# A change to a kernel

A Trainium2 kernel in raw Bass. Each change is traced through the code before it is run; then its result is given, and at the end why.

## The inputs

From the reference program:

~~~python
kernel_name = 'mk_perceiver_d1_seqx_r8_c9bd00'
~~~

The reference program's inputs, by name, type and shape:

~~~text
x: float32 [16, 32, 512]
ctx_4096: float32 [16, 512, 512]
L0_xattn_Wq: float32 [512, 512]
L0_xattn_Wk: float32 [512, 128]
L0_xattn_Wv: float32 [512, 128]
L0_xattn_Wo: float32 [512, 512]
L0_attn_Wq: float32 [512, 512]
L0_attn_Wk: float32 [512, 128]
L0_attn_Wv: float32 [512, 128]
L0_attn_Wo: float32 [512, 512]
L0_ffn_weight_q3: int8 [8192, 12]
L0_ffn_weight_norm: float32 [8192, 1]
L0_ffn_bias: float32 [512]
~~~

## The kernel

This version passes the check below. Parts that the changes do not touch are left out, as marked.

~~~python
from contextlib import ExitStack
import numpy as np
import concourse.bass as bass
from concourse import mybir
from concourse.alu_op_type import AluOpType as ALU
F32 = mybir.dt.float32
F32R = mybir.dt.float32r
BF16 = mybir.dt.bfloat16
I32 = mybir.dt.int32
U8 = mybir.dt.uint8
ACT = mybir.ActivationFunctionType
AX = mybir.AxisListType.X
P = 128
B, S, D, KEYS = 16, 32, 512, 512
HEADS, G, HD = 32, 8, 16
R = HEADS // G
KV = G * HD
C = D // P
KT = KEYS // P
TOK = B * S
TILES = TOK // P
BPT = P // S
GS = 32
SCALE = float(HD) ** -0.5
EPS = 1e-5
MASKED = -1e30
NGRP = D * TILES // GS
NTRIP = NGRP * GS // 8
CHUNKED = ("residual1", "queries", "keys_values")
STEPS = [(step, c) for step in ("residual1", "normalise1", "transpose1", "queries", "keys_values", "heads_to_columns",
# ... lines 31 to 33 left out
SPLIT_AT = {(14, 1): 0, (14, 2): 1, (14, 4): 2, (14, 5): 3, (14, 6): 4, (14, 7): 5}
EARLY = {(14, 3): [(0, 0)], (14, 5): [(1, 0)], (14, 7): [(2, 0)], (15, 0): [(3, 0), (4, 0)],
# ... lines 36 to 40 left out
LATE = [(0, 3), (1, 3), (2, 3), (3, 3), (6, 2), (7, 2), (8, 2), (4, 3), (9, 2), (10, 2), (5, 3), (11, 2), (12, 2),
# ... lines 42 to 45 left out
K_PART = (0, 0, 0, 1, 1, 2)
Q_PART = (0, 1, 2, 0, 1, 0)
SLOTS = len(K_PART)
STACK = SLOTS * HD
HALF = G // 2
MROWS = 3 * HALF
ROWS = STACK + MROWS
VW = HD + 1
TILE = 32
def constants():
# ... lines 56 to 59 left out
    rope = np.tile(rope, (P // S, 1, 1)).astype(np.float32)
# ... lines 61 to 71 left out
def perceiver(nc, x_d, ctx_d, xwq_d, xwk_d, xwv_d, xwo_d, swq_d, swk_d, swv_d, swo_d, q3_d, norm_d, bias_d,
# ... lines 73 to 75 left out
    with ExitStack() as ctx:
        def sb(name, shape, dt=F32):
            return ctx.enter_context(nc.sbuf_tensor(name, shape, dt))
        def sem(name):
            return ctx.enter_context(nc.semaphore(name))
        ident = sb("ident_sb", [P, P])
        ident_h = sb("ident_h", [P, P], BF16)
# ... lines 83 to 91 left out
        cx = sb("cx", [P, 2, KT, D])
        cT_h = sb("cT_h", [P, C, KEYS], F32R)
        cT_l = sb("cT_l", [P, C, KEYS], F32R)
        kparts = sb("kparts", [P, 2, 3, KEYS], BF16)
        kres = sb("kres", [P, KEYS])
        vT = sb("vT", [P, KEYS])
# ... lines 98 to 100 left out
        zeros = sb("zeros", [P, KEYS], BF16)
        negmax = sb("negmax", [P, 2, G])
        maxres = sb("maxres", [P, 2, HALF])
        mparts = sb("mparts", [P, 2, 3, HALF], BF16)
        rden = sb("rden", [P, 2, G])
        o_raw = sb("o_raw", [P, 2, P])
        o_sb = sb("o_sb", [P, 2, G, HD])
        oT = sb("oT", [P, TILES, R, P])
# ... lines 109 to 159 left out
        def bank(name):
            return ctx.enter_context(nc.psum_tensor(name, [P, 512], F32))
        b_t = bank("b_t")
        b_x = bank("b_x")
        b_k = bank("b_k")
        b_v = bank("b_v")
        b_s = bank("b_s")
        b_c = [bank(f"b_c{i}") for i in range(2)]
        b_d = bank("b_d")
        b_y = (b_t, b_s)
        bank_x, bank_y = (b_k, b_t, b_c[0], b_x), (b_v, b_s, b_c[1], b_d)
        names = """wkv_loaded consts_loaded ident_loaded x_loaded xwq_loaded sel_loaded packed_loaded
            wkv_high wkv_split identh_ready ones_ready ctx_transposed ctx_high ctx_low k_summed v_chunk k_high k_res
            k_mid k_low vT_ready v_transposed v_ready s_ready max_ready mpart_high mpart_res mpart_mid mpart_ready
            m_transposed mrows_ready st_ready exp_ready pv_ready oraw_ready oraw_transposed rden_ready o_ready o_transposed oT_ready
            ln1_step ln1_var ln1_std xh_ready xh_transposed xhT_ready q_summed q_high q_res q_mid q_low
            wq_ordered zeros_ready unpack_step unpacked w_scaled w_step w_ready w_transposed wT_high wT_ready swq_high swq_ready swkv_high swkv_ready pv_zero weights_loaded swkv_loaded swq_loaded tail_weights_loaded
            wo_summed x1_ready xn_transposed xnT_high xnT_ready
            sq_summed sq_turned q_rot_ready skv_summed sk_turned v2_ready k_rot_ready q_transposed q2T_ready spread_ready
            v_spread vbd_ready k_transposed k2T_ready kbd_ready ss_summed smax_ready ss_shifted p2_ready ssum_ready rsum_ready
# ... lines 180 to 182 left out
        (wkv_loaded, consts_loaded, ident_loaded, x_loaded, xwq_loaded, sel_loaded, packed_loaded,
         wkv_high, wkv_split, identh_ready, ones_ready, ctx_transposed, ctx_high, ctx_low, k_summed, v_chunk, k_high, k_res,
         k_mid, k_low, vT_ready, v_transposed, v_ready, s_ready, max_ready, mpart_high, mpart_res, mpart_mid, mpart_ready,
         m_transposed, mrows_ready, st_ready, exp_ready, pv_ready, oraw_ready, oraw_transposed, rden_ready, o_ready, o_transposed, oT_ready,
         ln1_step, ln1_var, ln1_std, xh_ready, xh_transposed, xhT_ready, q_summed, q_high, q_res, q_mid, q_low,
         wq_ordered, zeros_ready, unpack_step, unpacked, w_scaled, w_step, w_ready, w_transposed, wT_high, wT_ready, swq_high, swq_ready, swkv_high, swkv_ready, pv_zero, weights_loaded, swkv_loaded, swq_loaded, tail_weights_loaded,
         wo_summed, x1_ready, xn_transposed, xnT_high, xnT_ready,
         sq_summed, sq_turned, q_rot_ready, skv_summed, sk_turned, v2_ready, k_rot_ready, q_transposed, q2T_ready, spread_ready,
         v_spread, vbd_ready, k_transposed, k2T_ready, kbd_ready, ss_summed, smax_ready, ss_shifted, p2_ready, ssum_ready, rsum_ready,
# ... lines 192 to 195 left out
        ctx_loaded = [sem(f"ctx_loaded{i}") for i in range(2)]
        kstack_loaded = [sem(f"kstack_loaded{i}") for i in range(4)]
        qstack_loaded = [sem(f"qstack_loaded{i}") for i in range(4)]
        FIRST, LAST, TRIPS = -2, B + 1, 3
        def slots(eng, slot, start, after=None):
            for n in range(FIRST, start):
                slot(n, 0)
                if after is not None:
                    after(n)
            with eng.Fori(0, TRIPS) as trip:
                for n in range(start, start + 4):
                    slot(n, trip)
            for n in range(start + 4 * TRIPS, LAST + 1):
                slot(n, 0)
        def looped(trip):
            return not isinstance(trip, int)
        def live(m, trip):
            return looped(trip) or 0 <= m < B
        def wait(eng, semaphore, per, m, extra, trip):
            base = per * m + extra
            if looped(trip):
                assert base >= 0
                eng.wait_ge(semaphore, 4 * per * trip + base)
            elif base > 0:
                eng.wait_ge(semaphore, base)
        def wait_ring(eng, semaphores, m, trip, dmas=1):
            ring = len(semaphores)
            base = 16 * dmas * (m // ring + 1)
            if looped(trip):
                eng.wait_ge(semaphores[m % ring], 16 * dmas * (4 // ring) * trip + base)
            elif m >= 0:
                eng.wait_ge(semaphores[m % ring], base)
        def splits_keys(n, g, trip):
            if not looped(trip) and (n, g) in ((-1, 7), (0, 0)):
                return g == 7
            return g == 0 and live(n + 1, trip)
        def count(eng, semaphore, value):
            if value > 0:
                eng.wait_ge(semaphore, value)
# ... lines 235 to 242 left out
        def early(n, g, steps):
            for number, t in EARLY.get((n, g), ()):
                take(number, t, steps)
        def late(steps):
            for number, t in LATE:
                take(number, t, steps)
        block = ctx.enter_context(nc.Block())
        @block.sync
        def _(sp):
            def load_ctx(m, trip):
                sp.dma_start(cx[:, m % 2], ctx_d[4 * trip + m].rearrange("(p a) d -> p a d", a=KT)).then_inc(ctx_loaded[m % 2], 16)
            def stack_keys(m, part):
                for s in range(SLOTS):
                    if K_PART[s] == part:
                        sp.dma_start(kstack[HD * s:HD * s + HD, m % 4], kparts[:, m % 2, part]).then_inc(kstack_loaded[m % 4], 16)
# ... lines 258 to 274 left out
            def slot(n, trip):
                if not looped(trip):
                    load_weights(n)
                m = n + 1
                if looped(trip):
                    through, passed, transposed, split = (
                        sp.snap(step * trip + base) for step, base in
                        ((4 * G, max(1, G * (n - 2))), (4 * G, G * (n - 1)), (4 * C, C * m + C), (4, m + 1)))
                else:
                    through, passed, transposed, split = max(1, G * (n - 2)), G * (n - 1), C * m + C, m + 1
                if live(m, trip):
                    if looped(trip) or n >= 1:
                        sp.wait_ge(st_ready, through)
                    if not looped(trip) and m in (2, 3):
                        sp.wait_ge(unpacked, 1)
                    for part, done in enumerate((k_high, k_mid, k_low)):
                        sp.wait_ge(done, split)
                        stack_keys(m, part)
                        if part == 1 and live(n + 3, trip):
                            sp.wait_ge(ctx_transposed, transposed)
                            load_ctx(n + 3, trip)
                if live(n + 2, trip) and (looped(trip) or n >= 0):
                    if looped(trip) or n > 1:
                        sp.wait_ge(st_ready, passed)
                    stack_queries(n + 2, trip)
# ... lines 300 to 324 left out
        @block.gpsimd
        def _(pool):
            nc.gpsimd.memset(vaug[:, :, :, :, HD:VW], 1.0).then_inc(ones_ready, 1)
            nc.gpsimd.memset(zeros[:], 0.0).then_inc(zeros_ready, 1)
            pool.wait_ge(zeros_ready, 1)
            def key_parts(m, trip):
                wait(pool, k_res, 1, m, 1, trip)
                wait_ring(pool, kstack_loaded, m - 2, trip, SLOTS)
# ... lines 333 to 346 left out
            def slot(n, trip):
                if live(n - 1, trip):
                    max_parts(n - 1, 1, trip)
                if splits_keys(n, 0, trip):
                    key_parts(n + 1, trip)
                if live(n, trip):
                    max_parts(n, 0, trip)
                for g in range(G):
                    early(n, g, steps)
# ... lines 356 to 394 left out
        def _(act):
# ... lines 396 to 402 left out
            def key_high(m, trip):
                wait(act, k_summed, 1, m, 1, trip)
                wait_ring(act, kstack_loaded, m - 2, trip, SLOTS)
                nc.scalar.activation(kparts[:, m % 2, 0], b_k[:], ACT.Copy).then_inc(k_high, 1)
            def max_rows(m, half, trip):
                wait(act, m_transposed, 2, m, half + 1, trip)
                nc.scalar.activation(qstack[STACK:ROWS, m % 4, HALF * half:HALF * half + HALF],
                                     b_x[STACK:ROWS, 0:P // 2].bitcast(BF16).unsqueeze(1).to_broadcast([MROWS, HALF, P]),
                                     ACT.Copy).then_inc(mrows_ready, 1)
            def slot(n, trip):
                for g in range(G):
                    if splits_keys(n, g, trip):
                        key_high(n + 1 + g // 7, trip)
                    if g == 1 and live(n + 1, trip):
                        m = n + 1
                        wait(act, v_chunk, C, m, C, trip)
                        wait(act, v_transposed, 1, m, 0, trip)
                        nc.scalar.activation(vT[:], b_v[:], ACT.Copy).then_inc(vT_ready, 1)
                    if g % 2 == 0 and live(n + 2, trip):
                        m, c = n + 2, g // 2
                        wait(act, ctx_transposed, C, m, c + 1, trip)
                        wait(act, v_chunk, C, m - 1, c + 1, trip)
                        nc.scalar.activation(cT_h[:, c], b_t[:], ACT.Copy).then_inc(ctx_high, 1)
                        if not looped(trip):
                            head(n, g)
                    if g == 2 and live(n - 1, trip):
                        max_rows(n - 1, 1, trip)
                    if live(n - 1, trip):
                        m = n - 1
                        wait(act, st_ready, G, m, g + 1, trip)
                        wait(act, pv_ready, 2, m - 1, g // HALF + 1, trip)
                        nc.scalar.activation(pT[:, g], b_c[g % 2][:].rearrange("p (a n) -> p a n", a=KT),
                                             ACT.Exp, scale=SCALE).then_inc(exp_ready, 1)
                    if g == 2 and live(n - 2, trip):
                        m = n - 2
                        wait(act, pv_ready, 2, m, 2, trip)
                        wait(act, oraw_transposed, 1, m, 0, trip)
                        nc.scalar.activation(o_raw[:], b_d[:, 0:2 * P].rearrange("p (h n) -> p h n", h=2), ACT.Copy).then_inc(oraw_ready, 1)
                    if g == 7 and live(n, trip):
                        max_rows(n, 0, trip)
                    if (n, g) == (-1, 7):
                        for c in range(C):
                            act.wait_ge(w_transposed, c + 1)
                            nc.scalar.activation(wT_h[:, c], b_y[c % 2][:], ACT.Copy).then_inc(wT_high, 1)
                    if (n, g) in SPLIT_AT:
                        split_weights(SPLIT_AT[n, g])
                    early(n, g, steps)
# ... lines 450 to 490 left out
            def head(n, g):
                if (n, g) == (-2, 4):
                    act.wait_ge(ln1_var, 1)
                    nc.scalar.activation(rstd[:], mv[:, :, 1], ACT.Sqrt).then_inc(ln1_std, 1)
                if (n, g) == (-2, 6):
                    act.wait_ge(xwq_loaded, 16)
                    for c in (2, 3):
                        nc.scalar.activation(wq_dg[:, c].rearrange("p r (d g) -> p r d g", g=G),
                                             xwq[:, c].rearrange("p (g r d) -> p r d g", g=G, r=R), ACT.Copy).then_inc(wq_ordered, 1)
                    for t in range(TILES):
                        act.wait_ge(xh_transposed, t + 1)
                        nc.scalar.activation(xhT[:, :, P * t:P * t + P], (b_x, b_s, *b_c)[t][:].rearrange("p (c n) -> p c n", c=C),
                                             ACT.Copy).then_inc(xhT_ready, 1)
                if n == -1:
                    for r in (g // 2,):
                        act.wait_ge(q_summed, r + 1)
                        nc.scalar.activation(qparts[:, 0, :, r], b_c[r % 2][:].rearrange("p (b t) -> p b t", t=S),
                                             ACT.Copy).then_inc(q_high, 1)
                        act.wait_ge(q_res, r + 1)
                        nc.scalar.activation(qparts[:, 1, :, r], xh[:, r].rearrange("p (b t) -> p b t", t=S), ACT.Copy).then_inc(q_mid, 1)
# ... lines 511 to 519 left out
        def _(dve):
# ... lines 521 to 524 left out
                                    wkv_h[:, 0].rearrange("p c (d g) -> p c d g", g=G).bitcast(F32), ALU.subtract).then_inc(wkv_split, 1)
            nc.vector.tensor_tensor(wkv_l[:, 1], wkv_raw[:, 1], wkv_h[:, 1].bitcast(F32), ALU.subtract).then_inc(wkv_split, 1)
            def normalise(m, trip):
                acc = b_d[:, 2 * P:].rearrange("p (g v) -> p g v", v=TILE)
                wait(dve, oraw_transposed, 1, m, 1, trip)
                nc.vector.reciprocal(rden[:, m % 2], acc[:, :, HD]).then_inc(rden_ready, 1)
                wait(dve, rden_ready, 1, m, 1, trip)
                nc.vector.tensor_tensor(o_sb[:, m % 2], acc[:, :, 0:HD],
                                        rden[:, m % 2].unsqueeze(2).to_broadcast([P, G, HD]), ALU.mult).then_inc(o_ready, 1)
            def slot(n, trip):
                for g in range(G):
                    if live(n, trip):
                        wait(dve, s_ready, G, n, g + 1, trip)
                        if g % HALF == 0:
                            wait(dve, mpart_res, 2, n - 2, g // HALF + 1, trip)
                        nc.vector.tensor_reduce(negmax[:, n % 2, g:g + 1], b_s[:], AX, ALU.max, negate=True).then_inc(max_ready, 1)
                    if g == 6 and live(n - 2, trip):
                        m = n - 2
                        wait(dve, o_transposed, 1, m, 1, trip)
                        tile = m // BPT + trip
                        nc.vector.tensor_copy(oT[:, tile, :, S * (m % BPT):S * (m % BPT) + S],
                                              b_x[:, 0:P].rearrange("p (r t) -> p r t", r=R)).then_inc(oT_ready, 1)
                    if splits_keys(n, g, trip):
                        m = n + 1 + g // 7
                        wait(dve, k_high, 1, m, 1, trip)
                        wait(dve, k_low, 1, m - 1, 1, trip)
                        nc.vector.tensor_tensor(kres[:], b_k[:], kparts[:, m % 2, 0], ALU.subtract).then_inc(k_res, 1)
                    if g % 2 == 0 and live(n + 2, trip):
                        m, c = n + 2, g // 2
                        wait(dve, ctx_high, C, m, c + 1, trip)
                        nc.vector.tensor_tensor(cT_l[:, c], b_t[:], cT_h[:, c].bitcast(F32), ALU.subtract).then_inc(ctx_low, 1)
                        if not looped(trip):
                            head(n, g)
                    if g == 4 and live(n + 1, trip):
                        m = n + 1
                        wait(dve, v_transposed, 1, m, 1, trip)
                        nc.vector.tensor_copy(vaug[:, m % 4, :, :, 0:HD],
                                              b_x[:].rearrange("p (a g d) -> p a g d", a=KT, g=G)).then_inc(v_ready, 1)
                    if g == 3 and live(n - 2, trip):
                        normalise(n - 2, trip)
                    if (n, g) == (-1, 7):
                        for c in range(C):
                            dve.wait_ge(wT_high, c + 1)
                            nc.vector.tensor_tensor(wT_l[:, c], b_y[c % 2][:], wT_h[:, c].bitcast(F32), ALU.subtract).then_inc(wT_ready, 1)
                    if (n, g) in SPLIT_AT:
                        split_weights(SPLIT_AT[n, g])
                    early(n, g, steps)
            def unpack(piece):
                SHR, SHL, AND, OR = ALU.logical_shift_right, ALU.logical_shift_left, ALU.bitwise_and, ALU.bitwise_or
# ... lines 574 to 704 left out
            late(steps)
        @block.tensor
        def _(pe):
            def ctx_chunk(m, c, trip):
                if c == 0:
                    wait_ring(pe, ctx_loaded, m, trip)
                wait(pe, ctx_low, C, m, c, trip)
                for a in range(KT):
                    last = nc.tensor.transpose(b_t[:, P * a:P * a + P], cx[:, m % 2, a, P * c:P * c + P], ident[:])
                last.then_inc(ctx_transposed, 1)
            def project(m, which, c, trip):
                wait(pe, ctx_low, C, m, c + 1, trip)
                if c == 0:
                    wait(pe, vT_ready if which else k_res, 1, m, 0, trip)
                out = (b_k, b_v)[which][:]
                nc.tensor.matmul(out, wkv_h[:, which, c], cT_h[:, c], start=(c == 0), stop=False)
                nc.tensor.matmul(out, wkv_l[:, which, c], cT_h[:, c], start=False, stop=False)
                last = nc.tensor.matmul(out, wkv_h[:, which, c], cT_l[:, c], start=False, stop=(c == C - 1))
                if which == 1:
                    last.then_inc(v_chunk, 1)
                elif c == C - 1:
                    last.then_inc(k_summed, 1)
            def max_rows(m, half, trip):
                wait(pe, mpart_ready, 2, m, half + 1, trip)
                nc.tensor.transpose(b_x[STACK:ROWS, 0:P // 2].bitcast(BF16),
                                    mparts[:, half].rearrange("p k j -> p (k j)"), ident_h[:]).then_inc(m_transposed, 1)
            def times_v(m, half, trip):
                wait(pe, exp_ready, G, m, HALF * (half + 1), trip)
                if half == 0:
                    wait(pe, v_ready, 1, m, 1, trip)
                    wait(pe, o_ready, 1, m, 0, trip)
                    if not looped(trip) and m == 0:
                        pe.wait_ge(pv_zero, 1)
                for a in range(KT):
                    for j in range(HALF):
                        g = HALF * half + j
                        last = nc.tensor.matmul(b_d[TILE * j:TILE * j + VW, P * half:P * half + P], vaug[:, m % 4, a, g],
                                                pT[:, g, a], start=(a == 0), stop=(a == KT - 1))
                last.then_inc(pv_ready, 1)
            def slot(n, trip):
                for g in range(G):
# ... lines 746 to 749 left out
                        wait(pe, max_ready, G, n, g, trip)
                        nc.tensor.matmul(b_s[:], qstack[0:STACK, n % 4, g], kstack[0:STACK, n % 4, g],
                                         start=True, stop=True).then_inc(s_ready, 1)
                    if g == 0 and live(n + 2, trip):
                        ctx_chunk(n + 2, 0, trip)
                    if live(n - 1, trip):
                        m = n - 1
                        wait(pe, exp_ready, G, m, g - 1, trip)
# ... lines 758 to 767 left out
                    if g == 6 and live(n - 1, trip):
                        times_v(n - 1, 0, trip)
                    if g == 2 and live(n - 1, trip):
                        wait(pe, mrows_ready, 2, n - 1, 1, trip)
                        max_rows(n - 1, 1, trip)
                    if g == 3 and live(n + 1, trip):
                        m = n + 1
                        wait(pe, vT_ready, 1, m, 1, trip)
                        if live(n - 1, trip):
                            wait(pe, mrows_ready, 2, n - 1, 2, trip)
                        for a in range(KT):
                            last = nc.tensor.transpose(b_x[:, P * a:P * a + P], vT[:, P * a:P * a + P], ident[:])
                        last.then_inc(v_transposed, 1)
                    if g == 3 and live(n - 2, trip):
                        m = n - 2
                        wait(pe, oraw_ready, 1, m, 1, trip)
                        for half in range(2):
                            last = nc.tensor.transpose(b_d[:, P * (2 + half):P * (3 + half)], o_raw[:, half], ident[:])
                        last.then_inc(oraw_transposed, 1)
                    if not looped(trip) and n == -2 and g == 1:
                        pe.wait_ge(wkv_split, 2)
                    if g % 2 and live(n + 2, trip) and n != -1:
                        if g < 7:
                            ctx_chunk(n + 2, g // 2 + 1, trip)
                        project(n + 2, 0, g // 2, trip)
                    if g == 5 and live(n - 2, trip):
                        m = n - 2
                        if live(n + 1, trip):
                            wait(pe, v_ready, 1, n + 1, 1, trip)
                        elif live(n - 1, trip):
                            wait(pe, mrows_ready, 2, n - 1, 2, trip)
                        wait(pe, o_ready, 1, m, 1, trip)
                        nc.tensor.transpose(b_x[:, 0:P], o_sb[:, m % 2].rearrange("p g d -> p (g d)"), ident[:]).then_inc(o_transposed, 1)
                    if g == 6 and live(n, trip):
                        if live(n + 1, trip):
                            wait(pe, v_ready, 1, n + 1, 1, trip)
                        if live(n - 2, trip):
                            wait(pe, oT_ready, 1, n - 2, 1, trip)
                        if not looped(trip) and n == 0:
                            pe.wait_ge(identh_ready, 1)
                            pe.wait_ge(sel_loaded, 64)
                        max_rows(n, 0, trip)
                    if g == 0 and live(n + 1, trip):
                        project(n + 1, 1, C - 1, trip)
                    if g in (2, 4, 6) and live(n + 2, trip) and n != -1:
                        project(n + 2, 1, g // 2 - 1, trip)
                    if not looped(trip):
                        head(n, g)
                    early(n, g, steps)
# ... lines 817 to 826 left out
            def residual1(t, r):
                pe.wait_ge(oT_ready, BPT * (t + 1))
                if t == 0 and r == 0:
                    pe.wait_ge(weights_loaded, 16 * G)
                    pe.wait_ge(tail_weights_loaded, 16 * G)
                for semaphore, value in ((wT_ready, C), (wT_ready, C), (exp_ready, G * B))[t:t + 1]:
                    pe.wait_ge(semaphore, value)
                last = nc.tensor.matmul(bank_x[t][:], oT[:, t, r], wo[:, r], start=(r == 0), stop=(r == R - 1))
                if r == R - 1:
                    last.then_inc(wo_summed, 1)
            def transpose_rows(t, norm):
                pe.wait_ge(xn_ready[norm], t + 1)
                for semaphore, value in ((vT_ready, B), (max_ready, G * B), (exp_ready, G * B))[t:t + 1] if norm == 0 else ():
                    pe.wait_ge(semaphore, value)
                for c in range(C):
                    last = nc.tensor.transpose((bank_y, bank_x)[norm][t][:, P * c:P * c + P], xn[:, t, P * c:P * c + P], ident[:])
                last.then_inc((xn_transposed, xn2_transposed)[norm], 1)
# ... lines 844 to 890 left out
                                                vbd[:, t, b, KV // 2 * h:KV // 2 * (h + 1)], pT2[:, t, b, h], start=True, stop=True)
                last.then_inc(so_summed, 1)
            def residual2(t):
                pe.wait_ge(o2T_ready, t + 1)
                rows_by(lambda r: o2T[:, t, r].rearrange("p b t -> p (b t)"), lambda r: swo[:, r], R, bank_y[t][:], swo_summed)
            def feed_forward(t):
                pe.wait_ge(xnT2_ready, t + 1)
# ... lines 898 to 905 left out
                         transpose2=lambda t: transpose_rows(t, 1), feed_forward=feed_forward)
            def head(n, g):
                if (n, g) == (-2, 7):
                    for t in range(TILES):
                        pe.wait_ge(xh_ready, t + 1)
                        for c in range(C):
                            last = nc.tensor.transpose((b_x, b_s, *b_c)[t][:, P * c:P * c + P], xh[:, t, P * c:P * c + P], ident[:])
                        last.then_inc(xh_transposed, 1)
                if n == -1 and g % 2 == 0:
                    r = g // 2
                    if r > 0:
                        ctx_chunk(1, r, 0)
                    pe.wait_ge(xhT_ready, TILES)
                    pe.wait_ge(wq_ordered, C)
                    count(pe, q_res, r - 1)
                    for c in range(C):
                        last = nc.tensor.matmul(b_c[r % 2][:], wq_dg[:, c, r], xhT[:, c], start=(c == 0), stop=(c == C - 1))
                    last.then_inc(q_summed, 1)
                if (n, g) == (-1, 7):
                    for which, chunks in ((0, C), (1, C - 1)):
                        for c in range(chunks):
                            project(1, which, c, 0)
                    pe.wait_ge(w_ready, 1)
                    pe.wait_ge(ctx_low, 2 * C)
                    for c in range(C):
                        count(pe, wT_ready, c - 1)
                        for t in range(TILES):
                            at = D * t + P * c
                            last = nc.tensor.transpose(b_y[c % 2][:, P * t:P * t + P], wnat[:, at:at + P], ident[:])
                        last.then_inc(w_transposed, 1)
                    pe.wait_ge(wT_ready, C)
            pe.wait_ge(ident_loaded, 16)
            slots(pe, slot, 2)
            late(steps)
_INS = ["x", "ctx_4096", "L0_xattn_Wq", "L0_xattn_Wk", "L0_xattn_Wv", "L0_xattn_Wo", "L0_attn_Wq", "L0_attn_Wk",
        "L0_attn_Wv", "L0_attn_Wo", "L0_ffn_weight_q3", "L0_ffn_weight_norm", "L0_ffn_bias"]
def kernel(**inputs):
# ... lines 943 to 952 left out
    for name, a in arrays.items():
        feeds[f"in_{name}_dram"] = a
        args.append(nc.dram_tensor(f"in_{name}_dram", a.shape, _mybir.dt.from_np(a.dtype), kind="ExternalInput").ap())
    out = nc.dram_tensor("out_dram", (B, S, D), F32, kind="ExternalOutput").ap()
# ... lines 957 to 960 left out
~~~

## The check

Each version is built for the chip and then run in the instruction-level simulator with its race detector on. The run must end, and the outputs must be finite and agree with the reference within bounds. A version can fail by a data race, a semaphore race, a deadlock, NaN or inf, wrong values, a read of memory that it has not written, or a refusal by the build. The simulator fills memory that was never written with NaN and refuses most reads of bytes that still belong to an earlier tile.

## Change 1, to the kernel above

~~~diff
--- before.py
+++ after.py
@@ -101,7 +101,8 @@
         zeros = sb("zeros", [P, KEYS], BF16)
         negmax = sb("negmax", [P, 2, G])
         maxres = sb("maxres", [P, 2, HALF])
-        mparts = sb("mparts", [P, 2, 3, HALF], BF16)
+        mwide = sb("mwide", [P, 2, P], BF16)
+        mparts = mwide[:, :, STACK:ROWS].rearrange("p h (k j) -> p h k j", k=3)
         rden = sb("rden", [P, 2, G])
         o_raw = sb("o_raw", [P, 2, P])
         o_sb = sb("o_sb", [P, 2, G, HD])
@@ -166,14 +167,18 @@
         b_s = bank("b_s")
         b_c = [bank(f"b_c{i}") for i in range(2)]
         b_d = bank("b_d")
-        b_y = (b_t, b_s)
+        b_y = (b_x, b_s)
+        b_tx = (b_t, b_x)
+        o_rows = b_d[:, 2 * P:4 * P]
+        o_cols = b_d[:, 2 * P:3 * P]
+        m_rows = b_d[:, 3 * P:3 * P + P // 2].bitcast(BF16)
         bank_x, bank_y = (b_k, b_t, b_c[0], b_x), (b_v, b_s, b_c[1], b_d)
         names = """wkv_loaded consts_loaded ident_loaded x_loaded xwq_loaded sel_loaded packed_loaded
             wkv_high wkv_split identh_ready ones_ready ctx_transposed ctx_high ctx_low k_summed v_chunk k_high k_res
             k_mid k_low vT_ready v_transposed v_ready s_ready max_ready mpart_high mpart_res mpart_mid mpart_ready
             m_transposed mrows_ready st_ready exp_ready pv_ready oraw_ready oraw_transposed rden_ready o_ready o_transposed oT_ready
             ln1_step ln1_var ln1_std xh_ready xh_transposed xhT_ready q_summed q_high q_res q_mid q_low
-            wq_ordered zeros_ready unpack_step unpacked w_scaled w_step w_ready w_transposed wT_high wT_ready swq_high swq_ready swkv_high swkv_ready pv_zero weights_loaded swkv_loaded swq_loaded tail_weights_loaded
+            wq_ordered zeros_ready mwide_ready unpack_step unpacked w_scaled w_step w_ready w_transposed wT_high wT_ready swq_high swq_ready swkv_high swkv_ready pv_zero weights_loaded swkv_loaded swq_loaded tail_weights_loaded
             wo_summed x1_ready xn_transposed xnT_high xnT_ready
             sq_summed sq_turned q_rot_ready skv_summed sk_turned v2_ready k_rot_ready q_transposed q2T_ready spread_ready
             v_spread vbd_ready k_transposed k2T_ready kbd_ready ss_summed smax_ready ss_shifted p2_ready ssum_ready rsum_ready
@@ -185,7 +190,7 @@
          k_mid, k_low, vT_ready, v_transposed, v_ready, s_ready, max_ready, mpart_high, mpart_res, mpart_mid, mpart_ready,
          m_transposed, mrows_ready, st_ready, exp_ready, pv_ready, oraw_ready, oraw_transposed, rden_ready, o_ready, o_transposed, oT_ready,
          ln1_step, ln1_var, ln1_std, xh_ready, xh_transposed, xhT_ready, q_summed, q_high, q_res, q_mid, q_low,
-         wq_ordered, zeros_ready, unpack_step, unpacked, w_scaled, w_step, w_ready, w_transposed, wT_high, wT_ready, swq_high, swq_ready, swkv_high, swkv_ready, pv_zero, weights_loaded, swkv_loaded, swq_loaded, tail_weights_loaded,
+         wq_ordered, zeros_ready, mwide_ready, unpack_step, unpacked, w_scaled, w_step, w_ready, w_transposed, wT_high, wT_ready, swq_high, swq_ready, swkv_high, swkv_ready, pv_zero, weights_loaded, swkv_loaded, swq_loaded, tail_weights_loaded,
          wo_summed, x1_ready, xn_transposed, xnT_high, xnT_ready,
          sq_summed, sq_turned, q_rot_ready, skv_summed, sk_turned, v2_ready, k_rot_ready, q_transposed, q2T_ready, spread_ready,
          v_spread, vbd_ready, k_transposed, k2T_ready, kbd_ready, ss_summed, smax_ready, ss_shifted, p2_ready, ssum_ready, rsum_ready,
@@ -197,15 +202,15 @@
         kstack_loaded = [sem(f"kstack_loaded{i}") for i in range(4)]
         qstack_loaded = [sem(f"qstack_loaded{i}") for i in range(4)]
         FIRST, LAST, TRIPS = -2, B + 1, 3
-        def slots(eng, slot, start, after=None):
+        def slots(eng, slot, start, after=None, trips=TRIPS):
             for n in range(FIRST, start):
                 slot(n, 0)
                 if after is not None:
                     after(n)
-            with eng.Fori(0, TRIPS) as trip:
+            with eng.Fori(0, trips) as trip:
                 for n in range(start, start + 4):
                     slot(n, trip)
-            for n in range(start + 4 * TRIPS, LAST + 1):
+            for n in range(start + 4 * trips, LAST + 1):
                 slot(n, 0)
         def looped(trip):
             return not isinstance(trip, int)
@@ -277,22 +282,20 @@
                     load_weights(n)
                 m = n + 1
                 if looped(trip):
-                    through, passed, transposed, split = (
+                    passed, transposed, split = (
                         sp.snap(step * trip + base) for step, base in
-                        ((4 * G, max(1, G * (n - 2))), (4 * G, G * (n - 1)), (4 * C, C * m + C), (4, m + 1)))
+                        ((4 * G, max(1, G * (n - 1))), (4 * C, C * m + C), (4, m + 1)))
                 else:
-                    through, passed, transposed, split = max(1, G * (n - 2)), G * (n - 1), C * m + C, m + 1
+                    passed, transposed, split = G * (n - 1), C * m + C, m + 1
+                if live(n + 3, trip) and (looped(trip) or n >= -1):
+                    sp.wait_ge(ctx_transposed, transposed)
+                    load_ctx(n + 3, trip)
                 if live(m, trip):
-                    if looped(trip) or n >= 1:
-                        sp.wait_ge(st_ready, through)
                     if not looped(trip) and m in (2, 3):
                         sp.wait_ge(unpacked, 1)
                     for part, done in enumerate((k_high, k_mid, k_low)):
                         sp.wait_ge(done, split)
                         stack_keys(m, part)
-                        if part == 1 and live(n + 3, trip):
-                            sp.wait_ge(ctx_transposed, transposed)
-                            load_ctx(n + 3, trip)
                 if live(n + 2, trip) and (looped(trip) or n >= 0):
                     if looped(trip) or n > 1:
                         sp.wait_ge(st_ready, passed)
@@ -325,7 +328,9 @@
         @block.gpsimd
         def _(pool):
             nc.gpsimd.memset(vaug[:, :, :, :, HD:VW], 1.0).then_inc(ones_ready, 1)
+            nc.gpsimd.memset(mwide[:], 0.0).then_inc(mwide_ready, 1)
             nc.gpsimd.memset(zeros[:], 0.0).then_inc(zeros_ready, 1)
+            pool.wait_ge(mwide_ready, 1)
             pool.wait_ge(zeros_ready, 1)
             def key_parts(m, trip):
                 wait(pool, k_res, 1, m, 1, trip)
@@ -407,25 +412,25 @@
             def max_rows(m, half, trip):
                 wait(act, m_transposed, 2, m, half + 1, trip)
                 nc.scalar.activation(qstack[STACK:ROWS, m % 4, HALF * half:HALF * half + HALF],
-                                     b_x[STACK:ROWS, 0:P // 2].bitcast(BF16).unsqueeze(1).to_broadcast([MROWS, HALF, P]),
+                                     m_rows[STACK:ROWS].unsqueeze(1).to_broadcast([MROWS, HALF, P]),
                                      ACT.Copy).then_inc(mrows_ready, 1)
             def slot(n, trip):
                 for g in range(G):
                     if splits_keys(n, g, trip):
                         key_high(n + 1 + g // 7, trip)
-                    if g == 1 and live(n + 1, trip):
+                    if g % 2 == 0 and live(n + 2, trip):
+                        m, c = n + 2, g // 2
+                        wait(act, ctx_transposed, C, m, c + 1, trip)
+                        wait(act, v_chunk, C, m - 1, c + 1, trip)
+                        nc.scalar.activation(cT_h[:, c], b_tx[c % 2][:], ACT.Copy).then_inc(ctx_high, 1)
+                        if not looped(trip):
+                            head(n, g)
+                    if g == 2 and live(n + 1, trip):
                         m = n + 1
                         wait(act, v_chunk, C, m, C, trip)
                         wait(act, v_transposed, 1, m, 0, trip)
                         nc.scalar.activation(vT[:], b_v[:], ACT.Copy).then_inc(vT_ready, 1)
-                    if g % 2 == 0 and live(n + 2, trip):
-                        m, c = n + 2, g // 2
-                        wait(act, ctx_transposed, C, m, c + 1, trip)
-                        wait(act, v_chunk, C, m - 1, c + 1, trip)
-                        nc.scalar.activation(cT_h[:, c], b_t[:], ACT.Copy).then_inc(ctx_high, 1)
-                        if not looped(trip):
-                            head(n, g)
-                    if g == 2 and live(n - 1, trip):
+                    if g == 3 and live(n - 1, trip):
                         max_rows(n - 1, 1, trip)
                     if live(n - 1, trip):
                         m = n - 1
@@ -433,11 +438,17 @@
                         wait(act, pv_ready, 2, m - 1, g // HALF + 1, trip)
                         nc.scalar.activation(pT[:, g], b_c[g % 2][:].rearrange("p (a n) -> p a n", a=KT),
                                              ACT.Exp, scale=SCALE).then_inc(exp_ready, 1)
-                    if g == 2 and live(n - 2, trip):
+                    if g == 3 and live(n - 2, trip):
                         m = n - 2
                         wait(act, pv_ready, 2, m, 2, trip)
                         wait(act, oraw_transposed, 1, m, 0, trip)
                         nc.scalar.activation(o_raw[:], b_d[:, 0:2 * P].rearrange("p (h n) -> p h n", h=2), ACT.Copy).then_inc(oraw_ready, 1)
+                    if g == 7 and live(n - 2, trip):
+                        m = n - 2
+                        wait(act, o_transposed, 1, m, 1, trip)
+                        tile = m // BPT + trip
+                        nc.scalar.activation(oT[:, tile, :, S * (m % BPT):S * (m % BPT) + S],
+                                             o_cols.rearrange("p (r t) -> p r t", r=R), ACT.Copy).then_inc(oT_ready, 1)
                     if g == 7 and live(n, trip):
                         max_rows(n, 0, trip)
                     if (n, g) == (-1, 7):
@@ -525,7 +536,7 @@
                                     wkv_h[:, 0].rearrange("p c (d g) -> p c d g", g=G).bitcast(F32), ALU.subtract).then_inc(wkv_split, 1)
             nc.vector.tensor_tensor(wkv_l[:, 1], wkv_raw[:, 1], wkv_h[:, 1].bitcast(F32), ALU.subtract).then_inc(wkv_split, 1)
             def normalise(m, trip):
-                acc = b_d[:, 2 * P:].rearrange("p (g v) -> p g v", v=TILE)
+                acc = o_rows.rearrange("p (g v) -> p g v", v=TILE)
                 wait(dve, oraw_transposed, 1, m, 1, trip)
                 nc.vector.reciprocal(rden[:, m % 2], acc[:, :, HD]).then_inc(rden_ready, 1)
                 wait(dve, rden_ready, 1, m, 1, trip)
@@ -538,12 +549,6 @@
                         if g % HALF == 0:
                             wait(dve, mpart_res, 2, n - 2, g // HALF + 1, trip)
                         nc.vector.tensor_reduce(negmax[:, n % 2, g:g + 1], b_s[:], AX, ALU.max, negate=True).then_inc(max_ready, 1)
-                    if g == 6 and live(n - 2, trip):
-                        m = n - 2
-                        wait(dve, o_transposed, 1, m, 1, trip)
-                        tile = m // BPT + trip
-                        nc.vector.tensor_copy(oT[:, tile, :, S * (m % BPT):S * (m % BPT) + S],
-                                              b_x[:, 0:P].rearrange("p (r t) -> p r t", r=R)).then_inc(oT_ready, 1)
                     if splits_keys(n, g, trip):
                         m = n + 1 + g // 7
                         wait(dve, k_high, 1, m, 1, trip)
@@ -552,15 +557,15 @@
                     if g % 2 == 0 and live(n + 2, trip):
                         m, c = n + 2, g // 2
                         wait(dve, ctx_high, C, m, c + 1, trip)
-                        nc.vector.tensor_tensor(cT_l[:, c], b_t[:], cT_h[:, c].bitcast(F32), ALU.subtract).then_inc(ctx_low, 1)
+                        nc.vector.tensor_tensor(cT_l[:, c], b_tx[c % 2][:], cT_h[:, c].bitcast(F32), ALU.subtract).then_inc(ctx_low, 1)
                         if not looped(trip):
                             head(n, g)
-                    if g == 4 and live(n + 1, trip):
+                    if g == 3 and live(n + 1, trip):
                         m = n + 1
                         wait(dve, v_transposed, 1, m, 1, trip)
                         nc.vector.tensor_copy(vaug[:, m % 4, :, :, 0:HD],
-                                              b_x[:].rearrange("p (a g d) -> p a g d", a=KT, g=G)).then_inc(v_ready, 1)
-                    if g == 3 and live(n - 2, trip):
+                                              b_v[:].rearrange("p (a g d) -> p a g d", a=KT, g=G)).then_inc(v_ready, 1)
+                    if g == 4 and live(n - 2, trip):
                         normalise(n - 2, trip)
                     if (n, g) == (-1, 7):
                         for c in range(C):
@@ -705,17 +710,24 @@
             late(steps)
         @block.tensor
         def _(pe):
-            def ctx_chunk(m, c, trip):
-                if c == 0:
-                    wait_ring(pe, ctx_loaded, m, trip)
-                wait(pe, ctx_low, C, m, c, trip)
-                for a in range(KT):
-                    last = nc.tensor.transpose(b_t[:, P * a:P * a + P], cx[:, m % 2, a, P * c:P * c + P], ident[:])
-                last.then_inc(ctx_transposed, 1)
+            def ctx_part(m, c, a, trip):
+                if a == 0:
+                    if c == 0:
+                        wait_ring(pe, ctx_loaded, m, trip)
+                    wait(pe, ctx_low, C, m, c - 1, trip)
+                    if not looped(trip) and (m, c) == (1, 1):
+                        pe.wait_ge(xhT_ready, 1)
+                piece = nc.tensor.transpose(b_tx[c % 2][:, P * a:P * a + P], cx[:, m % 2, a, P * c:P * c + P], ident[:])
+                if a == KT - 1:
+                    piece.then_inc(ctx_transposed, 1)
+            def ctx_ahead(n, g, second, trip):
+                m, c = (n + 2, g // 2 + 1) if g < 6 else (n + 3, 0)
+                if live(m, trip):
+                    ctx_part(m, c, 2 * (g % 2) + second, trip)
             def project(m, which, c, trip):
                 wait(pe, ctx_low, C, m, c + 1, trip)
                 if c == 0:
-                    wait(pe, vT_ready if which else k_res, 1, m, 0, trip)
+                    wait(pe, v_ready if which else k_res, 1, m, 0, trip)
                 out = (b_k, b_v)[which][:]
                 nc.tensor.matmul(out, wkv_h[:, which, c], cT_h[:, c], start=(c == 0), stop=False)
                 nc.tensor.matmul(out, wkv_l[:, which, c], cT_h[:, c], start=False, stop=False)
@@ -726,8 +738,8 @@
                     last.then_inc(k_summed, 1)
             def max_rows(m, half, trip):
                 wait(pe, mpart_ready, 2, m, half + 1, trip)
-                nc.tensor.transpose(b_x[STACK:ROWS, 0:P // 2].bitcast(BF16),
-                                    mparts[:, half].rearrange("p k j -> p (k j)"), ident_h[:]).then_inc(m_transposed, 1)
+                wait(pe, mrows_ready, 2, m, half, trip)
+                nc.tensor.transpose(m_rows, mwide[:, half], ident_h[:]).then_inc(m_transposed, 1)
             def times_v(m, half, trip):
                 wait(pe, exp_ready, G, m, HALF * (half + 1), trip)
                 if half == 0:
@@ -750,8 +762,10 @@
                         wait(pe, max_ready, G, n, g, trip)
                         nc.tensor.matmul(b_s[:], qstack[0:STACK, n % 4, g], kstack[0:STACK, n % 4, g],
                                          start=True, stop=True).then_inc(s_ready, 1)
-                    if g == 0 and live(n + 2, trip):
-                        ctx_chunk(n + 2, 0, trip)
+                    if not looped(trip) and (n, g) == (FIRST, 0):
+                        for a in range(KT):
+                            ctx_part(0, 0, a, trip)
+                    ctx_ahead(n, g, 0, trip)
                     if live(n - 1, trip):
                         m = n - 1
                         wait(pe, exp_ready, G, m, g - 1, trip)
@@ -768,49 +782,37 @@
                     if g == 6 and live(n - 1, trip):
                         times_v(n - 1, 0, trip)
                     if g == 2 and live(n - 1, trip):
-                        wait(pe, mrows_ready, 2, n - 1, 1, trip)
                         max_rows(n - 1, 1, trip)
                     if g == 3 and live(n + 1, trip):
-                        m = n + 1
-                        wait(pe, vT_ready, 1, m, 1, trip)
+                        wait(pe, vT_ready, 1, n + 1, 1, trip)
+                        for a in range(KT):
+                            last = nc.tensor.transpose(b_v[:, P * a:P * a + P], vT[:, P * a:P * a + P], ident[:])
+                        last.then_inc(v_transposed, 1)
+                    if g == 4 and live(n - 2, trip):
+                        m = n - 2
+                        wait(pe, oraw_ready, 1, m, 1, trip)
+                        wait(pe, oT_ready, 1, m, 0, trip)
                         if live(n - 1, trip):
                             wait(pe, mrows_ready, 2, n - 1, 2, trip)
-                        for a in range(KT):
-                            last = nc.tensor.transpose(b_x[:, P * a:P * a + P], vT[:, P * a:P * a + P], ident[:])
-                        last.then_inc(v_transposed, 1)
-                    if g == 3 and live(n - 2, trip):
-                        m = n - 2
-                        wait(pe, oraw_ready, 1, m, 1, trip)
                         for half in range(2):
-                            last = nc.tensor.transpose(b_d[:, P * (2 + half):P * (3 + half)], o_raw[:, half], ident[:])
+                            last = nc.tensor.transpose(o_rows[:, P * half:P * half + P], o_raw[:, half], ident[:])
                         last.then_inc(oraw_transposed, 1)
-                    if not looped(trip) and n == -2 and g == 1:
-                        pe.wait_ge(wkv_split, 2)
-                    if g % 2 and live(n + 2, trip) and n != -1:
-                        if g < 7:
-                            ctx_chunk(n + 2, g // 2 + 1, trip)
-                        project(n + 2, 0, g // 2, trip)
-                    if g == 5 and live(n - 2, trip):
-                        m = n - 2
-                        if live(n + 1, trip):
-                            wait(pe, v_ready, 1, n + 1, 1, trip)
-                        elif live(n - 1, trip):
-                            wait(pe, mrows_ready, 2, n - 1, 2, trip)
-                        wait(pe, o_ready, 1, m, 1, trip)
-                        nc.tensor.transpose(b_x[:, 0:P], o_sb[:, m % 2].rearrange("p g d -> p (g d)"), ident[:]).then_inc(o_transposed, 1)
+                    if g == 6 and live(n - 2, trip):
+                        wait(pe, o_ready, 1, n - 2, 1, trip)
+                        nc.tensor.transpose(o_cols, o_sb[:, n % 2].rearrange("p g d -> p (g d)"), ident[:]).then_inc(o_transposed, 1)
                     if g == 6 and live(n, trip):
-                        if live(n + 1, trip):
-                            wait(pe, v_ready, 1, n + 1, 1, trip)
-                        if live(n - 2, trip):
-                            wait(pe, oT_ready, 1, n - 2, 1, trip)
                         if not looped(trip) and n == 0:
                             pe.wait_ge(identh_ready, 1)
+                            pe.wait_ge(mwide_ready, 1)
                             pe.wait_ge(sel_loaded, 64)
                         max_rows(n, 0, trip)
-                    if g == 0 and live(n + 1, trip):
-                        project(n + 1, 1, C - 1, trip)
-                    if g in (2, 4, 6) and live(n + 2, trip) and n != -1:
-                        project(n + 2, 1, g // 2 - 1, trip)
+                    if not looped(trip) and n == -2 and g == 2:
+                        pe.wait_ge(wkv_split, 2)
+                    if g < 2 and live(n + 1, trip):
+                        project(n + 1, 1, 2 + g, trip)
+                    if g >= 2 and live(n + 2, trip) and n != -1:
+                        project(n + 2, *((0, 0), (0, 1), (1, 0), (0, 2), (1, 1), (0, 3))[g - 2], trip)
+                    ctx_ahead(n, g, 1, trip)
                     if not looped(trip):
                         head(n, g)
                     early(n, g, steps)
@@ -828,7 +830,6 @@
                 pe.wait_ge(oT_ready, BPT * (t + 1))
                 if t == 0 and r == 0:
                     pe.wait_ge(weights_loaded, 16 * G)
-                    pe.wait_ge(tail_weights_loaded, 16 * G)
                 for semaphore, value in ((wT_ready, C), (wT_ready, C), (exp_ready, G * B))[t:t + 1]:
                     pe.wait_ge(semaphore, value)
                 last = nc.tensor.matmul(bank_x[t][:], oT[:, t, r], wo[:, r], start=(r == 0), stop=(r == R - 1))
@@ -836,7 +837,7 @@
                     last.then_inc(wo_summed, 1)
             def transpose_rows(t, norm):
                 pe.wait_ge(xn_ready[norm], t + 1)
-                for semaphore, value in ((vT_ready, B), (max_ready, G * B), (exp_ready, G * B))[t:t + 1] if norm == 0 else ():
+                for semaphore, value in ((v_ready, B), (max_ready, G * B), (exp_ready, G * B))[t:t + 1] if norm == 0 else ():
                     pe.wait_ge(semaphore, value)
                 for c in range(C):
                     last = nc.tensor.transpose((bank_y, bank_x)[norm][t][:, P * c:P * c + P], xn[:, t, P * c:P * c + P], ident[:])
@@ -891,6 +892,8 @@
                                                 vbd[:, t, b, KV // 2 * h:KV // 2 * (h + 1)], pT2[:, t, b, h], start=True, stop=True)
                 last.then_inc(so_summed, 1)
             def residual2(t):
+                if t == 0:
+                    pe.wait_ge(tail_weights_loaded, 16 * G)
                 pe.wait_ge(o2T_ready, t + 1)
                 rows_by(lambda r: o2T[:, t, r].rearrange("p b t -> p (b t)"), lambda r: swo[:, r], R, bank_y[t][:], swo_summed)
             def feed_forward(t):
@@ -906,6 +909,7 @@
                          transpose2=lambda t: transpose_rows(t, 1), feed_forward=feed_forward)
             def head(n, g):
                 if (n, g) == (-2, 7):
+                    pe.wait_ge(ctx_low, C)
                     for t in range(TILES):
                         pe.wait_ge(xh_ready, t + 1)
                         for c in range(C):
@@ -913,8 +917,6 @@
                         last.then_inc(xh_transposed, 1)
                 if n == -1 and g % 2 == 0:
                     r = g // 2
-                    if r > 0:
-                        ctx_chunk(1, r, 0)
                     pe.wait_ge(xhT_ready, TILES)
                     pe.wait_ge(wq_ordered, C)
                     count(pe, q_res, r - 1)
@@ -922,7 +924,7 @@
                         last = nc.tensor.matmul(b_c[r % 2][:], wq_dg[:, c, r], xhT[:, c], start=(c == 0), stop=(c == C - 1))
                     last.then_inc(q_summed, 1)
                 if (n, g) == (-1, 7):
-                    for which, chunks in ((0, C), (1, C - 1)):
+                    for which, chunks in ((0, C), (1, 2)):
                         for c in range(chunks):
                             project(1, which, c, 0)
                     pe.wait_ge(w_ready, 1)
@@ -935,7 +937,7 @@
                         last.then_inc(w_transposed, 1)
                     pe.wait_ge(wT_ready, C)
             pe.wait_ge(ident_loaded, 16)
-            slots(pe, slot, 2)
+            slots(pe, slot, 2, trips=2)
             late(steps)
 _INS = ["x", "ctx_4096", "L0_xattn_Wq", "L0_xattn_Wk", "L0_xattn_Wv", "L0_xattn_Wo", "L0_attn_Wq", "L0_attn_Wk",
         "L0_attn_Wv", "L0_attn_Wo", "L0_ffn_weight_q3", "L0_ffn_weight_norm", "L0_ffn_bias"]
~~~

### Trace

1. Hunks in order:
 - `mparts` becomes columns 96:108 of the new `mwide` [P,2,128].
 - `b_y` becomes `(b_x, b_s)`. New names: `b_tx`, `o_rows` (b_d 256:512), `o_cols` (b_d 256:384), and `m_rows` (b_d 384:448, seen as 128 bf16).
 - `mwide_ready` is added, and `slots` gains `trips`.
 - SP drops `through`, moves `load_ctx` first, and clamps `passed`.
 - Pool zeroes `mwide` and waits.
 - ACT reads `m_rows` and alternates `b_tx`. `vT` goes to g=2, `max_rows(.,1)` and `o_raw` to g=3, and ACT gains the oT copy at g=7.
 - DVE loses the oT copy, reads `b_v` for `vaug` at g=3, and normalises at g=4.
 - PE splits context transposes into `ctx_part`, reorders `project`, puts V transposes in `b_v` and O and M transposes in `b_d`, moves the `tail_weights_loaded` wait, and loops twice.

2. `mwide` shapes: STACK=6·16=96, MROWS=12, ROWS=108. `rearrange(... k=3)` gives j=4=HALF. The transpose reads [128,128] bf16 and writes [128,128] bf16, which is 64 fp32 columns. Row 96+i receives column 96+i, so `m_rows[STACK:ROWS]` holds the wanted rows. The remaining columns are zero from the memset. `pool.wait_ge(mwide_ready, 1)` precedes Pool's work, and PE waits for it at (0,6) before the first `max_rows`. `max_parts` is left out; its printed calls are on Pool.

3. Are context banks reused too early? Chunk c goes to `b_tx[c % 2]` after `ctx_low >= 4m+c-1`. For m=5, c=2 that is 21, so chunk (5,0) has been read. For m=5, c=0 it is 19, so chunk (4,2) has been read, the last in b_t. At g=0..7 the pieces are a=0,1 / 2,3 of c=1, then c=2, c=3, then c=0 of n+3. All four pieces of each chunk appear. ACT at g=2 needs c=1, which PE finished at g=1.

4. Prologue on b_x: chunk (0,3) is transposed at (-2,4..5). `head(-2,7)` writes xh into b_x after the new `ctx_low, C`. Chunk (1,1) at (-1,0) waits `xhT_ready, 1`, ACT's b_x read. At (-1,7), b_t holds chunk (2,0), so `b_y` uses b_x, whose chunk (1,3) is done by `ctx_low, 2*C`. Chunk (2,1) at (0,0) follows `wT_ready, C`. These orders hold.

5. Trip range: with PE start 2 and three trips, n=13 would transpose m=16, which does not exist. `trips=2` covers n=2..9 in the loop and n=10..17 unrolled, where `live(m, trip)` stops at 15. Loop waits scale by 4·per, so their values remain exact.

6. SP without `through`: `stack_keys(n+1)` overwrites the slot of n-3, needing st_ready ≥ 8(n-2). The previous slot's `passed` is 8((n-1)-1), the same number. At m=15 (n=14), slot 13 waited for 96=8·12. `load_ctx(n+3)` waits for 4(n+1)+4 transposes, which frees `cx[(n+1)%2]`. PE needs load n+3 at slot n g=6, while SP needs only older PE work, so no cycle appears.

7. Projection order from g=2: K0,K1,V0,K2,V1,K3, then V2,V3 at the next g=0,1. ACT overwrites `cT_h[c]` only after v_chunk 4(m-1)+c+1. V_c always follows K_c on PE, and the Trainium skill's TensorE page says MATMULs complete in program order. At (-1,7) K0..3,V0,V1 run, with V2,V3 at slot 0. This gives four V chunks.

8. b_v: V sum, then the ACT vT read, then transposes after `vT_ready`, then the DVE copy, then `project(.,1,0)` after `v_ready >= m`. In slot n, g=4 needs v_ready n+2, which DVE g=3 supplies. In the tail, `transpose_rows(0,0)` now waits `v_ready, B`, the new last reader.

9. b_d is one bank for pv, O and M, so disjoint columns do not suffice: the Trainium skill's PSUM page makes bank × quadrant the unit to guard. At g=6 PE runs `times_v(n-1,0)` after o_ready(n-2), then the O transpose, then `max_rows(n,0)`. Can ACT's oT read overlap the M write? ACT at g=7 first runs exp, waiting st_ready 8(n-1)+8. PE produces that at g=7, after the M transpose. The oT read is therefore later for n=2..16.

10. At g=2 `max_rows(n-1,1)` waits mrows_ready 2(n-1)+1, an ACT increment after oT(n-3). ACT reads M and then o_raw at g=3. PE at g=4 waits `oraw_ready`, `oT_ready` and mrows 2(n-1)+2. DVE normalises, and `o_ready` guards g=6. The bf16 transpose clears the bank's bits, but it falls between whole `times_v` groups, never inside one, by the printed lines.

11. The second pv half, `times_v(n-2,1)`, must be called by about g=2, in unprinted PE lines. Its own wait is exp_ready, incremented in ACT's slot n-1 before oT(n-3). For live n-1, the scores with max rows need mrows_ready 2(n-1)+1, which comes after oT(n-3), though the wait line is unprinted. At n=17, n-1 is not live. `times_v(15,1)` then could write b_d beside oT(14). PE's tail steps interleaved at slots 16 and 17 may or may not wait on later ACT work; `EARLY` is partly unprinted. This remains open and cannot be called certain.

12. oT on ACT: n-2=0..3 in the loop gives tile 0+trip, with offsets 32·(m%4). ACT's loop already used n-2 and n+2, so its start is 2. ACT may read PSUM and write SBUF, so the operands are legal. `residual1` waits `oT_ready` whichever engine increments it.

13. Tail banks: b_t and b_x last hold chunks (15,2) and (15,3), and PE waited ctx_low 64 in slot 13. b_d for t=3 follows `oT_ready` 16 from residual1(3). The removed tail-weight wait returns in `residual2` at t==0. What those DMAs load is left out; nothing printed reads `swo` before it.

14. `pv_zero` is awaited only in slot 1, while `max_rows(0,0)` writes b_d in slot 0. The memset is unprinted. PE has by then waited on DVE maxima through `mpart_ready`, which covers a memset early on DVE.

15. Weighing: values, slots and wait counts check out, and no cycle was found. The riskiest new access is ACT's oT read of b_d. The exp wait `st_ready, G, m, g + 1` closes its front side. Its back side at slot 17 against `times_v(15,1)` depends on unseen lines, so a bank race is the main alternative. The forecast is a pass, with moderate confidence.

Verdict before the run: it passes the check (chance of passing: 60 in 100).

### Result

The version failed with a data race.

~~~text
PsumBankConflict: PSUM bank conflict (core 0): PE WRITE(b_d) and the earlier Activation READ(b_d) both use PSUM bank 7, partitions 0-31, and nothing orders them: the earlier instruction is Activation instruction #322 and engine PE is only synchronized with Activation instructions through #321.
Prior Instruction I-1313 : ACT Activation wait:S[o_transposed]>=15 out=[dt.float32@oT_set+1600:[[2048, 128], [128, 4], [1, 32]]] in=[dt.float32@b_d_set+256:[[512, 128], [1, 128]], 0, 1, 0] func=ActivationFunctionType.Copy  update:S[oT_ready]++1
Current Instruction I-4490 :  PE Matmult wait:S[exp_ready]>=128 out=[dt.float32@b_d_set+128:[[512, 17], [1, 128]]] in=[dt.float32@region_set+2048:[[11264, 128], [1, 128]], dt.float32@vaug_set+1700:[[2176, 128], [1, 17]]] start_tensor_calc=True stop_tensor_calc=False tile_size=(128, 32) tile_position=(0, 0) 
~~~

## Trying a fix

Step 11 left this access open. `exp_ready>=128` is `times_v(15, 1)`, `o_transposed>=15` the read for oT(14), Activation #322; PE's last order is #321, likely that exp. The second half must wait for oT(m-1), count m; a wait in `times_v` covers every caller.

~~~diff
--- before.py
+++ after.py
@@ -748,4 +748,6 @@
                     if not looped(trip) and m == 0:
                         pe.wait_ge(pv_zero, 1)
+                else:
+                    wait(pe, oT_ready, 1, m, 0, trip)
                 for a in range(KT):
                     for j in range(HALF):
~~~

For m=15 PE now waits `oT_ready` 15, the very increment of the reported read. That copy needs only the O transpose PE issued at g=6 of slot 16 and earlier ACT work, so no cycle should arise; in the loop the base is m, not negative, and scales by four. The remaining risk is a second fault in the tail after slot 17, where bank reuse and steps interleaved by left-out lines have not yet been run. Chance of passing: 84 in 100.

The patched version passed the check.

The pass confirms that `oT_ready` 15 closes the reported pair and that the added wait neither deadlocks nor uncovers a second fault in the check; the patched version was not run on a chip. It cures the fault. The wait covers the second half of every m from 1, where `mrows_ready` likely orders PE already; at m=15 it gives up the overlap of that half with the oT(14) copy.

## Why change 1 failed

The case turns on the unit of guarding: the Trainium skill's PSUM page takes bank × quadrant, so disjoint columns of `b_d` need an order too. Before the change the copy ran on DVE from `b_x`, so this write had no such reader beside it. A chip would be harmed when the two overlap: the same page gives `PSUM_COLLISION`, status 1004 and wrong read data. Not run.

The trace in hindsight. Step 11 named the exact pair, "`times_v(15,1)` then could write b_d beside oT(14)", then left it open on the chance that tail steps wait on later ACT work. Step 15 turned that into a pass.

The printed waits place the write without the unprinted call. `o_raw` for m=15 waits `pv_ready, 2, m, 2`, which is 32 and comes only from `times_v(15, 1)`. PE's `wait(pe, oT_ready, 1, m, 0, trip)` at slot 17, g=4 follows `oraw_ready` for m=15, so it comes after that write. Step 10 cited this wait as protection without asking which write it precedes. In `residual1`, `BPT * (t + 1)` asks for 12 at t=2 and 16 at t=3. The 16 needs the m=15 copy, which itself needs `times_v(15, 1)`, so that wait is also too late.

Step 9's order concerns the M write at g=6 only, and `max_rows(n,0)` needs `live(n)`, so at n=16 there is no M write at g=6. The step says nothing about the next pv write.

To carry over. When a read moves to another engine or into another PSUM bank, list every access by the other engines to that bank and its quadrants, and find the wait that orders each one with the new read. Repeat this for the last items, where a `live` guard removes the intermediate wait.
